# A change to a kernel

A Trainium2 kernel in Tile for eight cores. Each change is traced through the code before it is run; then its result is given, and at the end why.

## The inputs

From the reference program:

~~~python
kernel_name = 'mk_hybrid_d1_jaxref_r8_67a14b'
~~~

The reference program's inputs, by name, type and shape, before any split over the cores:

~~~text
L0_attn_a_x: bfloat16 [2, 2048, 128]
L0_attn_a_norm_w: bfloat16 [128]
L0_attn_a_in_proj_w: bfloat16 [772, 128]
L0_attn_a_conv_w: bfloat16 [256, 4]
L0_attn_a_conv_b: bfloat16 [256]
L0_attn_a_A_log: bfloat16 [4]
L0_attn_a_D: bfloat16 [4]
L0_attn_a_dt_bias: bfloat16 [4]
L0_attn_a_out_proj_w: bfloat16 [128, 256]
L0_attn_b_Wq: bfloat16 [128, 128]
L0_attn_b_Wk: bfloat16 [128, 128]
L0_attn_b_Wv: bfloat16 [128, 128]
L0_attn_b_Wo: bfloat16 [128, 128]
L0_ffn_norm_g: bfloat16 [128]
L0_ffn_norm_b: bfloat16 [128]
L0_ffn_slot_g: bfloat16 [128]
L0_ffn_slot_b: bfloat16 [128]
L0_ffn_scale: bfloat16 [1]
L0_ffn_slot_embeds: bfloat16 [16, 64, 128]
L0_ffn_Wg: bfloat16 [16, 128, 256]
L0_ffn_bg: bfloat16 [16, 256]
L0_ffn_Wu: bfloat16 [16, 128, 256]
L0_ffn_bu: bfloat16 [16, 256]
L0_ffn_Wd: bfloat16 [16, 256, 128]
L0_ffn_bd: bfloat16 [16, 128]
~~~

## The kernel

This version passes the check below.

~~~python
import numpy as np
import ml_dtypes
from concourse import masks, mybir
import concourse.bass as bass
A = mybir.ActivationFunctionType
O = mybir.AluOpType
AX = mybir.AxisListType
BF = mybir.dt.bfloat16
F32 = mybir.dt.float32
ALL8 = [list(range(8))]
EXPSET = "natural_log_exp_and_others"
NEGBIG = -30000.0
def input_shard_spec():
    e8 = ("core_a", "core_b", "hbm")
    return {
        "L0_attn_a_x": ("core_a", ("core_b", "hbm"), None),
        "L0_ffn_slot_embeds": (e8, None, None),
        "L0_ffn_Wg": (e8, None, None),
        "L0_ffn_bg": (e8, None),
        "L0_ffn_Wu": (e8, None, None),
        "L0_ffn_bu": (e8, None),
        "L0_ffn_Wd": (e8, None, None),
        "L0_ffn_bd": (e8, None),
    }
def _consts():
    k = np.arange(128)[:, None]
    t = np.arange(128)[None, :]
    cols = {}
    cols["tri"] = np.concatenate([(k <= t), np.ones((128, 384))], axis=1)
    cols["ntri"] = -1.0 * (k <= t)
    cols["suf"] = (k > t)
    cols["neg"] = NEGBIG * (k > t)
    cols["bmask"] = np.repeat((k // 8) == np.arange(16)[None, :], 9, axis=1)
    cols["tri64"] = ((k % 64) <= np.arange(64)[None, :])
    cols["hm"] = ((k // 8) % 4 == np.arange(4)[None, :])
    off, parts, at = {}, [], 0
    for n, v in cols.items():
        v = np.asarray(v, np.float32)
        off[n] = (at, v.shape[1])
        at += v.shape[1]
        parts.append(v)
    return np.concatenate(parts, axis=1).astype(ml_dtypes.bfloat16), off
def _sels():
    sel = np.zeros((4, 640))
    for i in range(4):
        sel[i, i * 128:(i + 1) * 128] = 1
    sel[0, 512:576] = 1
    sel[1, 576:640] = 1
    return sel.astype(ml_dtypes.bfloat16)
def _table():
    t = np.zeros((8, 36), np.float32)
    for p in range(8):
        q, b = p % 4, p // 4
        if q:
            t[p, p - 1] = 1
        for j in range(4):
            for i in range(4):
                t[p, 8 + j * 4 + i] = 1.0 if j < i < q else 0.0
            t[p, 24 + j] = 0.0 if j < q else NEGBIG
            t[p, 28 + j] = 1.0 if j < q else 0.0
    return t
def kernel(tc, ins, outs):
    nc = tc.nc
    V, S, G, P = nc.vector, nc.scalar, nc.gpsimd, nc.tensor
    out = outs[0]
    I = lambda n: ins["L0_" + n]
    cdata, coff = _consts()
    cdram = nc.inline_tensor(cdata, name="k_consts")
    sdram = nc.inline_tensor(_sels(), name="k_sels")
    tdram = nc.inline_tensor(_table(), name="k_table")
    pid = nc.partition_id()
    bat = pid // 4
    with (
        tc.sbuf_pool(name="sb", bufs=1) as sb,
        tc.manual_schedule(engines={mybir.EngineType.Activation}),
    ):
        pp = None
        cnt = [0]
        nb1 = [8]
        def T(shape, dt=BF, name=None):
            cnt[0] += 1
            return sb.tile(shape, dt, name=name or f"t{cnt[0]}")
        def PS1(shape, dt=F32):
            cnt[0] += 1
            return pp.tile(shape, dt, name=f"p{cnt[0]}", tag="b1", bufs=nb1[0])
        def PS2(shape, dt=F32):
            cnt[0] += 1
            return pp.tile(shape, dt, name=f"p{cnt[0]}", tag="b2", bufs=2)
        def PSA(shape=None):
            cnt[0] += 1
            return pp.tile([128, 512], F32, name=f"p{cnt[0]}", tag="acc", bufs=2)
        def PSL(shape, dt=F32):
            cnt[0] += 1
            return pp.tile(shape, dt, name=f"p{cnt[0]}", tag="L", bufs=4)
        mm = lambda o, l, r, s=True, e=True: P.matmul(o, lhsT=l, rhs=r, start=s, stop=e)
        def gather(dst, src, pattern="R p f -> S p R f", a2a=False):
            with tc.collective(replica_groups=ALL8, shared_outs=[dst], sems=1) as cc:
                kw = {"rearrange": pattern} if a2a else {"repeat": pattern}
                inc = cc.remote_dma_broadcast_einops(dst, src, remote_sem=cc.sems[0], **kw)
                cc.wait_inc(cc.sems[0], inc, acquire=[dst])
        x0 = T([128, 4, 128], BF, "x0")
        nc.sync.dma_start(out=x0[:], in_=I("attn_a_x")[0].rearrange("(p j) d -> p j d", p=128))
        win = T([128, 6, 128], BF, "win")
        nc.sync.dma_start(out=win[:], in_=I("attn_a_in_proj_w")[0:768, :].rearrange("(c p) d -> p c d", p=128))
        cst = T([128, cdata.shape[1]], BF, "cst")
        convw = T([128, 2, 4], BF, "convw")
        nc.sync.dma_start(out=convw[:], in_=I("attn_a_conv_w")[:, :].rearrange("(c p) k -> p c k", p=128))
        vec = T([128, 8], BF, "vec")
        def col(dst, src, q=nc.sync):
            q.dma_start(out=dst, in_=src)
        col(vec[:, 0:1], I("attn_a_norm_w")[:].unsqueeze(1))
        wdt = T([4, 128], BF, "wdt")
        nc.sync.dma_start(out=wdt[:], in_=I("attn_a_in_proj_w")[768:772, :])
        nc.sync.dma_start(out=cst[:], in_=cdram[:, :])
        alog = T([128, 3, 4], BF, "alog")
        col(alog[:, 0, :], I("attn_a_A_log")[:].unsqueeze(0).broadcast_to([128, 4]))
        col(alog[:, 1, :], I("attn_a_dt_bias")[:].unsqueeze(0).broadcast_to([128, 4]))
        S.preload_act_table_set(EXPSET)
        cb = T([128, 4], F32, "cb")
        E1, E2 = 1e-5, 1e-6
        for i, v in enumerate([E1, E1 * E2, E1 * E1, 0.0]):
            G.memset(cb[:, i:i + 1], v)
        idt = T([128, 128], BF, "idt")
        masks.make_identity(nc, idt[:])
        ident = idt[:]
        tbl = T([128, 36], F32, "tbl")
        G.dma_start(out=tbl[:], in_=tdram[bass.ds(pid, 1), :].broadcast_to([128, 36]))
        convb = T([128, 2], BF, "convb")
        col(convb[:], I("attn_a_conv_b")[:].rearrange("(c p) -> p c", p=128), G)
        se = T([128, 128], BF, "se")
        G.dma_start(out=se[:], in_=I("ffn_slot_embeds")[:, :, :].rearrange("e s d -> (e s) d"))
        col(vec[:, 3:4], I("ffn_slot_g")[:].unsqueeze(1), G)
        col(vec[:, 4:5], I("ffn_slot_b")[:].unsqueeze(1), G)
        col(vec[:, 5:6], I("ffn_scale")[:].unsqueeze(0).broadcast_to([128, 1]), G)
        col(alog[:, 2, :], I("attn_a_D")[:].unsqueeze(0).broadcast_to([128, 4]))
        wout = T([128, 256], BF, "wout")
        nc.sync.dma_start(out=wout[:], in_=I("attn_a_out_proj_w")[:, :])
        for i, n in enumerate(["ffn_norm_g", "ffn_norm_b"]):
            col(vec[:, 1 + i:2 + i], I(n)[:].unsqueeze(1))
        sels = T([4, 640], BF, "sels")
        nc.sync.dma_start(out=sels[:], in_=sdram[:, :])
        wg = T([128, 2, 256], BF, "wg")
        wu = T([128, 2, 256], BF, "wu")
        wd = T([128, 2, 2, 128], BF, "wd")
        nc.sync.dma_start(out=wg[:], in_=I("ffn_Wg")[:, :, :].rearrange("e d f -> d e f"))
        nc.sync.dma_start(out=wu[:], in_=I("ffn_Wu")[:, :, :].rearrange("e d f -> d e f"))
        nc.sync.dma_start(out=wd[:], in_=I("ffn_Wd")[:, :, :].rearrange("e (t p) o -> p e t o", p=128))
        bgu = T([4, 2, 128], BF, "bgu")
        nc.sync.dma_start(out=bgu[:, 0, :], in_=I("ffn_bg")[:, :].rearrange("e (t p) -> (e t) p", p=128))
        nc.sync.dma_start(out=bgu[:, 1, :], in_=I("ffn_bu")[:, :].rearrange("e (t p) -> (e t) p", p=128))
        bdr = T([2, 128], BF, "bdr")
        nc.sync.dma_start(out=bdr[:], in_=I("ffn_bd")[:, :])
        wqkvo = T([128, 4, 128], BF, "wqkvo")
        for i, n in enumerate("qkvo"):
            nc.sync.dma_start(out=wqkvo[:, i, :], in_=I("attn_b_W" + n)[:, :])
        K = {n: cst[:, a:a + w] for n, (a, w) in coff.items()}
        def stats_j(st, mv, xt, j):
            V.bn_stats(st[:, j, :], xt[:, j, :])
            V.bn_aggr(mv[:, j, :], st[:, j, :])
        def stats(xt):
            st = T([128, 4, 6], F32)
            mv = T([128, 4, 2], F32)
            for j in range(4):
                stats_j(st, mv, xt, j)
            return mv
        def rsq(var, n, mult, bias):
            ln = T([128, n], F32)
            r = T([128, n], F32)
            S.activation(ln[:], var, A.Ln, bias=bias, scale=mult)
            S.activation(r[:], ln[:], A.Exp, scale=-0.5)
            return r
        ALLE = {mybir.EngineType.DVE, mybir.EngineType.PE}
        nat = lambda ap: ap.rearrange("p (a b) -> p b a", b=4)
        def stats_pair(st, mv, xt, q, mid=lambda: None):
            for j in (2 * q, 2 * q + 1):
                V.bn_stats(st[:, j, :], xt[:, j, :])
                if j % 2 == 0:
                    mid()
            for j in (2 * q, 2 * q + 1):
                V.bn_aggr(mv[:, j, :], st[:, j, :])
        with (
            tc.psum_pool(name="ps1", bufs=1) as pp,
            tc.manual_schedule(engines=ALLE),
        ):
            wT = T([128, 4, 128], BF, "wT")
            wdtT = T([128, 4], BF, "wdtT")
            nwb = T([128, 1], F32, "nwb")
            nw = nwb[:]
            vf = T([128, 8], F32, "vf")
            cwf = T([128, 2, 4], F32, "cwf")
            cvf = T([128, 4], F32, "cvf")
            xnT = T([128, 515], BF, "xnT")
            xnt = xnT[:, 3:515]
            mv0 = stats(x0)
            r2 = rsq(mv0[:, :, 1], 4, 1.0 + E2, cb[:, 1:2])
            pw = PS1([128, 512], BF)
            for i, c in enumerate([0, 1, 4, 5]):
                P.transpose(pw[:, 128 * i:128 * i + 128], win[:, c, :], ident)
            pd = PS1([128, 4], BF)
            P.transpose(pd[:], wdt[:], ident[0:4, 0:4])
            pwm = PS1([128, 512])
            for _ in range(3):
                mm(pwm[:], ident, win[:, 0:4, :].rearrange("p c d -> p (c d)"))
            V.tensor_copy(cwf[:], convw[:])
            V.tensor_copy(nwb[:], vec[:, 0:1])
            nmr = T([128, 4], F32)
            xn = T([128, 4, 128], BF, "xn")
            px = [PS1([128, 4, 128]) for _ in range(2)]
            dg = T([128, 2, 4, 128], BF, "dg")
            wx = T([128, 2, 4, 128], BF, "wx")
            def dgk(c, k):
                V.tensor_scalar(dg[:, c, k, :], ident, cwf[:, c, k:k + 1], None, op0=O.mult)
                mm(px[c][:, k, :], win[:, 2 + c, :], dg[:, c, k, :])
            for k in range(3):
                dgk(0, k)
            V.scalar_tensor_tensor(nmr[:], mv0[:, :, 0], -1.0, r2[:], op0=O.mult, op1=O.mult)
            for j in (0, 2):
                V.tensor_scalar(xn[:, j, :], x0[:, j, :], mv0[:, j, 0:1], r2[:, j:j + 1], op0=O.subtract, op1=O.mult)
            for j in (1, 3):
                S.activation(xn[:, j, :], x0[:, j, :], A.Identity, bias=nmr[:, j:j + 1], scale=r2[:, j:j + 1])
            V.tensor_scalar(wT[:].rearrange("p a b -> p (a b)"), pw[:], nw, None, op0=O.mult)
            V.tensor_scalar(wdtT[:], pd[:], nw, None, op0=O.mult)
            dgk(0, 3)
            pt = PS1([128, 4, 128], BF)
            for j in (0, 2, 1, 3):
                P.transpose(pt[:, j, :], xn[:, j, :], ident)
            for _ in range(2):
                mm(pwm[:], ident, win[:, 0:4, :].rearrange("p c d -> p (c d)"))
            S.activation(wx[:, 0], px[0][:], A.Copy, scale=nw)
            hsend = T([128, 4], BF, "hsend")
            V.tensor_copy(hsend[:], pt[:, :, 127])
            hrec = T([128, 8, 4], BF, "hrec")
            with tc.high_priority():
                gather(hrec[:], hsend[:])
            V.tensor_copy(nat(xnt), pt[:])
            nA = T([128, 4], F32, "nA")
            S.activation(nA[:], alog[:, 0, :], A.Exp)
            r1 = rsq(mv0[:, :, 1], 4, 1.0, cb[:, 0:1])
            st = T([128, 6], F32)
            smv = T([128, 2], F32)
            V.bn_stats(st[:], se[:])
            V.bn_aggr(smv[:], st[:])
            sr = rsq(smv[:, 1:2], 1, 1.0, cb[:, 0:1])
            pdt = PS1([128, 4, 4])
            for j in range(4):
                mm(pdt[:, j, :], xnt[:, 128 * j:128 * j + 128], wdtT[:])
            pbt = PS1([128, 4, 128])
            for j in range(4):
                mm(pbt[:, j, :], xnt[:, 128 * j:128 * j + 128], wT[:, 2, :])
            u = T([128, 4, 4], F32)
            V.tensor_tensor(u[:], pdt[:], alog[:, 1, :].unsqueeze(1).broadcast_to([128, 4, 4]), op=O.add)
            ua = T([128, 4, 4], F32)
            S.activation(ua[:], u[:], A.Abs)
            S.activation(ua[:], ua[:], A.Exp, scale=-1.0)
            S.activation(ua[:], ua[:], A.Ln, bias=1.0)
            for k in range(2):
                dgk(1, k)
            hm1 = T([128, 3, 8], F32)
            V.tensor_tensor(hm1[:], hrec[:, :, 1:4].rearrange("p r f -> p f r"),
                            tbl[:, 0:8].unsqueeze(1).broadcast_to([128, 3, 8]), op=O.mult)
            hm2 = T([128, 3], F32)
            V.tensor_reduce(hm2[:], hm1[:], axis=AX.X, op=O.add)
            V.tensor_copy(xnT[:, 0:3], hm2[:])
            dt = T([128, 4, 4], F32, "dt")
            V.scalar_tensor_tensor(dt[:], u[:], 0.0, ua[:], op0=O.max, op1=O.add)
            a = T([128, 4, 4], BF, "a")
            V.scalar_tensor_tensor(a[:], dt[:], -1.0, nA[:].unsqueeze(1).broadcast_to([128, 4, 4]), op0=O.mult, op1=O.mult)
            abig = T([128, 16, 64], BF, "abig")
            G.tensor_copy(abig[:], a[:].rearrange("p j h -> p (j h)").unsqueeze(2).broadcast_to([128, 16, 64]))
            al = lambda j, c: abig[:, 4 * j + 2 * c:4 * j + 2 * c + 2, :].rearrange("p h d -> p (h d)")
            pxc = [PS1([128, 512]) for _ in range(2)]
            def conv(c):
                for k in (3, 2, 1, 0):
                    mm(pxc[c][:], wx[:, c, k, :], xnT[:, k:k + 512], k == 3, k == 0)
            conv(0)
            ones = K["tri"][:, 128:256]
            tri = K["tri"][:, 0:128]
            pW = PS1([128, 4, 4, 4])
            mm(pW[:], K["suf"], a[:].unsqueeze(2).broadcast_to([128, 4, 4, 4]), True, False)
            for m in range(1, 4):
                mm(pW[:, 0:m, m:4, :], ones, a[:, m, :].unsqueeze(1).unsqueeze(1).broadcast_to([128, m, 4 - m, 4]), False, m == 3)
            pT = PS1([128, 4])
            for j in range(4):
                mm(pT[:], ones, a[:, j, :], j == 0, j == 3)
            W = T([128, 4, 4, 4], F32, "W")
            S.activation(W[:], pW[:], A.Exp)
            for k in range(2, 4):
                dgk(1, k)
            V.tensor_scalar(wx[:, 1].rearrange("p k d -> p (k d)"), px[1][:].rearrange("p k d -> p (k d)"), nw, None, op0=O.mult)
            conv(1)
            V.tensor_copy(cvf[:, 0:2], convb[:])
            for hh in range(2):
                V.tensor_copy(cvf[64 * hh:64 * hh + 64, 2:4], alog[64 * hh:64 * hh + 64, 2, hh::2])
            rp = T([128, 4], F32)
            nm = T([128, 4], F32)
            V.tensor_scalar(rp[:], r1[:], 1.0, None, op0=O.add)
            V.scalar_tensor_tensor(nm[:], mv0[:, :, 0], -1.0, r1[:], op0=O.mult, op1=O.mult)
            xres = T([128, 4, 128], F32, "xres")
            for j in range(4):
                G.tensor_scalar(xres[:, j, :], x0[:, j, :], rp[:, j:j + 1], nm[:, j:j + 1], op0=O.mult, op1=O.add)
            Btok = T([128, 4, 128], BF, "Btok")
            V.tensor_copy(Btok[:], pbt[:])
            WD = T([128, 4, 4], F32, "WD")
            V.tensor_tensor(WD[:], W[:, :, 3, :], dt[:], op=O.mult)
            pb = PS1([128, 512])
            mm(pb[:], wT[:, 2, :], xnt)
            pc = PS1([128, 512])
            mm(pc[:], wT[:, 3, :], xnt)
            BT = T([128, 512], BF, "BT")
            CT = T([128, 512], BF, "CT")
            pz = [PS1([128, 512]) for _ in range(2)]
            for c in range(2):
                mm(pz[c][:], wT[:, c, :], xnt)
            spf = T([128, 132], F32, "spl")
            V.tensor_copy(spf[:, 128:132], pT[:])
            dD = T([128, 2, 128], BF, "dD")
            for c in range(2):
                V.tensor_scalar(dD[:, c, :], ident, cvf[:, 2 + c:3 + c], None, op0=O.mult)
            xcT = T([128, 2, 512], BF, "xcT")
            zs = T([128, 2, 512], BF, "zs")
            for c in range(2):
                S.activation(xcT[:, c, :], pxc[c][:], A.Silu, bias=cvf[:, c:c + 1])
            S.copy(CT[:], pc[:])
            for c in range(2):
                S.activation(zs[:, c, :], pz[c][:], A.Silu)
            S.preload_act_table_set(EXPSET)
            V.tensor_copy(vf[:, 1:6], vec[:, 1:6])
            seh = T([128, 128], BF)
            V.tensor_scalar(seh[:], se[:], smv[:, 0:1], sr[:], op0=O.subtract, op1=O.mult)
            sgb = T([128, 2], F32)
            V.scalar_tensor_tensor(sgb[:], vf[:, 3:5], -1.0, vf[:, 5:6].broadcast_to([128, 2]), op0=O.mult, op1=O.mult)
            pse = PS1([128, 128], BF)
            P.transpose(pse[:], seh[:], ident)
            seT1 = T([128, 128], BF, "seT1")
            V.tensor_scalar(seT1[:], pse[:], sgb[:, 0:1], sgb[:, 1:2], op0=O.mult, op1=O.add)
            seT = T([128, 8, 128], BF, "seT")
            gather(seT[:], seT1[:])
            V.tensor_copy(BT[:], pb[:])
            pxt = PS1([128, 4, 2, 128], BF)
            for c in range(2):
                for j in range(4):
                    P.transpose(pxt[:, j, c, :], xcT[:, c, 128 * j:128 * j + 128], ident)
            pG = PS1([128, 4, 128])
            pLs = {}
            def decay(j):
                pLs[j] = PS1([128, 4, 128])
                mm(pLs[j][:], K["ntri"], a[:, j, :].unsqueeze(2).broadcast_to([128, 4, 128]), True, False)
                mm(pLs[j][:], ident, K["neg"].unsqueeze(1).broadcast_to([128, 4, 128]), False, False)
                for h in range(4):
                    mm(pLs[j][:, h, :], a[:, j, h:h + 1].broadcast_to([128, 128]), tri, False, h == 3)
            for j in range(4):
                mm(pG[:, j, :], BT[:, 128 * j:128 * j + 128], CT[:, 128 * j:128 * j + 128])
            decay(0)
            pxv = pxt[:].rearrange("p j c (g d) -> p (j c g) d", g=2)
            dxe = T([128, 4, 4, 64], BF, "dxe")
            dtx = T([128, 4, 4, 64], BF, "dtx")
            pS = PS1([128, 256])
            for q in range(2):
                V.tensor_tensor(dxe[:, 2 * q:2 * q + 2].rearrange("p j h d -> p (j h) d"), pxv[:, 8 * q:8 * q + 8],
                                WD[:, 2 * q:2 * q + 2].rearrange("p j h -> p (j h)").unsqueeze(2).broadcast_to([128, 8, 64]), op=O.mult)
                for j in (2 * q, 2 * q + 1):
                    mm(pS[:], Btok[:, j, :], dxe[:, j].rearrange("p h d -> p (h d)"), j == 0, j == 3)
            Es = {0: T([128, 4, 128], BF)}
            S.activation(Es[0][:], pLs[0][:], A.Exp)
            S.copy(spf[:].bitcast(BF)[:, 0:256], pS[:])
            srf = T([128, 8, 132], F32, "srec")
            with tc.high_priority():
                gather(srf[:], spf[:])
            decay(1)
            W2 = T([128, 4, 4, 4], F32, "W2")
            srec = srf[:].bitcast(BF)
            V.tensor_tensor(dtx[:].rearrange("p j h d -> p (j h) d"), pxv,
                            dt[:].rearrange("p j h -> p (j h)").unsqueeze(2).broadcast_to([128, 16, 64]), op=O.mult)
            Gs = T([128, 4, 128], BF, "Gs")
            V.tensor_copy(Gs[:], pG[:])
            M = T([128, 4, 4, 128], BF, "M")
            Es[1] = T([128, 4, 128], BF)
            S.activation(Es[1][:], pLs[1][:], A.Exp)
            S.copy(W2[:], W[:])
            dxl = [T([128, j, 4, 64], BF, f"dxl{j}") for j in range(1, 4)]
            for j in range(1, 4):
                G.tensor_tensor(dxl[j - 1][:], dtx[:, 0:j], W2[:, 0:j, j - 1, :].unsqueeze(3).broadcast_to([128, j, 4, 64]), op=O.mult)
            for j in range(4):
                if j > 1:
                    Es[j] = T([128, 4, 128], BF)
                    S.activation(Es[j][:], pLs[j][:], A.Exp)
                V.tensor_tensor(M[:, j], Es[j][:], Gs[:, j, :].unsqueeze(1).broadcast_to([128, 4, 128]), op=O.mult)
                if j < 2:
                    decay(j + 2)
            Rz = T([128, 2, 512], BF, "Rz")
            Rc = T([128, 2, 512], BF, "Rc")
            for c in range(2):
                pR = PS1([128, 512])
                for j in range(4):
                    mm(pR[:, 128 * j:128 * j + 128], al(j, c), tri)
                S.activation(Rz[:, c, :], pR[:], A.Exp)
            Tl = srec[:, bass.ds(bat * 4, 4), 256:264].bitcast(F32)
            wm = T([128, 3, 4, 4], F32)
            V.tensor_tensor(wm[:], Tl.rearrange("p i h -> p h i").unsqueeze(1).broadcast_to([128, 3, 4, 4]),
                            tbl[:, 8:20].rearrange("p (j i) -> p j i", i=4).unsqueeze(2).broadcast_to([128, 3, 4, 4]), op=O.mult)
            wsum = T([128, 3, 4], F32)
            V.tensor_reduce(wsum[:], wm[:], axis=AX.X, op=O.add)
            V.tensor_tensor(wsum[:], wsum[:], tbl[:, 24:27].unsqueeze(2).broadcast_to([128, 3, 4]), op=O.add)
            wx3 = T([128, 3, 4], F32)
            S.activation(wx3[:], wsum[:], A.Exp)
            py = [PS1([128, 512]) for _ in range(2)]
            for c in range(2):
                mm(py[c][:], dD[:, c, :], xcT[:, c, :], True, False)
            for j in range(4):
                for h in range(4):
                    mm(py[h // 2][64 * (h % 2):64 * (h % 2) + 64, 128 * j:128 * j + 128], dtx[:, j, h, :], M[:, j, h, :], False, j == 3)
            for c in range(2):
                pR2 = PS1([128, 512])
                for j in range(4):
                    mm(pR2[:, 128 * j:512], al(j, c), K["tri"][:, 0:512 - 128 * j], j == 0, j == 3)
                S.activation(Rc[:, c, :], pR2[:], A.Exp)
            for c in range(2):
                G.tensor_tensor(Rc[:, c, :], Rc[:, c, :], zs[:, c, :], op=O.mult)
            V.tensor_tensor(Rz[:], Rz[:], zs[:], op=O.mult)
            hw = T([128, 3, 4, 64], BF)
            V.tensor_tensor(hw[:], srec[:, bass.ds(bat * 4, 3), 0:256].rearrange("p j (h d) -> p j h d", h=4),
                            wx3[:].unsqueeze(3).broadcast_to([128, 3, 4, 64]), op=O.mult)
            hin = T([128, 256], BF, "hin")
            hwf = hw[:].rearrange("p j h d -> p j (h d)")
            V.tensor_tensor(hin[:], hwf[:, 0, :], hwf[:, 1, :], op=O.add)
            V.tensor_tensor(hin[:], hin[:], hwf[:, 2, :], op=O.add)
            Hl = T([128, 3, 256], BF, "Hl")
            for q, js in enumerate(((1, 2), (3,))):
                pH = PS1([128, len(js), 256])
                for j in js:
                    for jj in range(j):
                        mm(pH[:, j - js[0], :], Btok[:, jj, :], dxl[j - 1][:, jj].rearrange("p h d -> p (h d)"), jj == 0, jj == j - 1)
                S.copy(Hl[:, js[0] - 1:js[-1], :], pH[:])
            po = PS1([128, 2, 128], BF)
            for c in range(2):
                P.transpose(po[:, c, :], wout[:, 128 * c:128 * c + 128], ident)
            woT = T([128, 2, 128], BF, "woT")
            S.copy(woT[:], po[:])
            ya = T([128, 2, 512], BF, "ya")
            yb = T([128, 2, 512], BF, "yb")
            yc = T([128, 2, 512], BF, "yc")
            G.memset(yb[:, :, 0:128], 0.0)
            for c in range(2):
                V.tensor_tensor(ya[:, c, :], py[c][:], zs[:, c, :], op=O.mult)
            for c in range(2):
                pyc = PS1([128, 512])
                mm(pyc[:], hin[:, 128 * c:128 * c + 128], CT[:])
                V.tensor_tensor(yc[:, c, :], pyc[:], Rc[:, c, :], op=O.mult)
            for c in range(2):
                pyl = PS1([128, 512])
                for j in range(1, 4):
                    mm(pyl[:, 128 * j:128 * j + 128], Hl[:, j - 1, 128 * c:128 * c + 128], CT[:, 128 * j:128 * j + 128])
                V.tensor_tensor(yb[:, c, 128:512], pyl[:, 128:512], Rz[:, c, 128:512], op=O.mult)
            va = T([128, 4, 16, 9], BF, "va")
            kvp = T([128, 4, 144], BF, "kvp")
            G.memset(va[:, :, :, 8:9], 1.0)
            G.memset(kvp[:, 0, :], 0.0)
            hmf = T([128, 4], F32)
            G.tensor_copy(hmf[:], K["hm"])
            pq = PS1([128, 4, 128], BF)
            for i in range(4):
                P.transpose(pq[:, i, :], wqkvo[:, i, :], ident)
            laT = T([128, 4, 128], BF, "laT")
            S.copy(laT[:], pq[:])
            lrow = T([128, 8], F32, "lrow")
            S.copy(lrow[:], tbl[:, 28:36])
            lmask = T([128, 3, 128], BF, "lmask")
            for r_ in range(3):
                G.tensor_scalar(lmask[:, r_, :], ident, lrow[:, r_:r_ + 1], None, op0=O.mult)
            pO = [PS1([128, 128]) for _ in range(4)]
            str4 = lambda t_, c, j: nat(t_[:, c, :])[:, j, :]
            for i, (s_, c) in enumerate((s_, c) for s_ in (ya, yc) for c in range(2)):
                for j in range(4):
                    mm(pO[j][:], str4(s_, c, j), woT[:, c, :], i == 0, False)
            x1 = T([128, 4, 128], F32, "x1")
            st1 = T([128, 4, 6], F32)
            mv1 = T([128, 4, 2], F32)
            def x1_out(q):
                for j in (2 * q, 2 * q + 1):
                    for c in range(2):
                        mm(pO[j][:], str4(yb, c, j), woT[:, c, :], False, c == 1)
                for j in (2 * q, 2 * q + 1):
                    V.tensor_tensor(x1[:, j, :], pO[j][:], xres[:, j, :], op=O.add)
                stats_pair(st1, mv1, x1, q)
            x1_out(0)
            x1_out(1)
            for _ in range(4):
                mm(PS1([128, 512])[:], ident, cst[:, 0:512])
        tri64 = K["tri64"]
        zrow = kvp[0:1, 0, 0:128]
        def warm(n, alloc=None):
            for _ in range(n):
                p = (alloc or PSA)([128, 512])
                mm(p[:], ident, cst[:, 0:512])
        def ln_pairs(xin, mv, emit_x, mult, bias, tag, half, nwarm, wide=True):
            xh = T([128, 4, 129], BF, tag + "xh")
            if wide:
                G.memset(xh[:, :, 128:129], 1.0)
            nmr = T([128, 4], F32)
            ln = T([128, 4], F32)
            r = T([128, 4], F32)
            pt = [PS1([128, 2, 128], BF) for _ in range(2)]
            sl = [slice(0, 2), slice(2, 4)]
            def rsq2(q):
                S.activation(ln[:, sl[q]], mv[:, sl[q], 1], A.Ln, bias=bias, scale=mult)
                S.activation(r[:, sl[q]], ln[:, sl[q]], A.Exp, scale=-0.5)
            def scale_act():
                V.scalar_tensor_tensor(nmr[:, 1:2], mv[:, 1:2, 0], -1.0, r[:, 1:2], op0=O.mult, op1=O.mult)
                S.activation(xh[:, 1, 0:128], xin[:, 1, :], A.Identity, bias=nmr[:, 1:2], scale=r[:, 1:2])
            def scale_dve(j):
                V.tensor_scalar(xh[:, j, 0:128], xin[:, j, :], mv[:, j, 0:1], r[:, j:j + 1], op0=O.subtract, op1=O.mult)
            emit_x(0)
            rsq2(0)
            emit_x(1, scale_act)
            rsq2(1)
            scale_dve(0)
            warm(nwarm)
            for j in (0, 1):
                P.transpose(pt[j // 2][:, j % 2, :], xh[:, j, 0:128], ident)
            evac, use = half(pt)
            evac(0)
            warm(1)
            for j in (2, 3):
                scale_dve(j)
                P.transpose(pt[j // 2][:, j % 2, :], xh[:, j, 0:128], ident)
            evac(1)
            for q in range(2):
                use(q)
            return xh
        def ffn(xin, mv, emit_x, tag, last=False):
            xaT = T([128, 512], BF, tag + "xaT")
            Ls, Pms, pTs, PTs, pDs = {}, {}, {}, {}, {}
            def half(pt):
                def evac_(q):
                    o, i_ = xaT[:, 256 * q:256 * q + 256], pt[q][:].rearrange("p b a -> p (b a)")
                    if q:
                        V.tensor_scalar(o, i_, vf[:, 1:2], vf[:, 2:3], op0=O.mult, op1=O.add)
                    else:
                        S.activation(o, i_, A.Identity, scale=vf[:, 1:2], bias=vf[:, 2:3])
                def use(q):
                    for t in range(4):
                        if not q:
                            Ls[t] = PSL([128, 512])
                        mm(Ls[t][:, 256 * q:256 * q + 256], seT[:, t, :], xaT[:, 256 * q:256 * q + 256])
                return evac_, use
            xh = ln_pairs(xin, mv, emit_x, 1.0 + E1, cb[:, 2:3], tag, half, 5 if last else 4)
            snf = T([128, 8, 66], F32, tag + "snd")
            snd = snf[:].bitcast(BF)
            seF = seT[:].rearrange("p a b -> p (a b)")
            def logit(t):
                Ls[t] = PSL([128, 512])
                mm(Ls[t][:], seT[:, t, :], xaT[:])
            def copyPT(t):
                PTs[t] = sb.tile([128, 4, 128], BF, name=f"PT{tag}{t}", tag="PT", bufs=3)
                V.tensor_copy(PTs[t][:], pTs[t][:])
            def disp(t):
                q, i = t // 2, t % 2
                if i == 0:
                    pDs[q] = PSA()[:, 0:258].rearrange("p (i f) -> p i f", i=2)
                for j in range(4):
                    mm(pDs[q][:, i, :], PTs[t][:, j, :], xh[:, j, :], j == 0, j == 3)
            def evac(q):
                e = S.copy
                e(snd[:, 2 * q:2 * q + 2, 0:128], pDs[q][:, :, 0:128])
                e(snf[:, 2 * q:2 * q + 2, 64:65], pDs[q][:, :, 128:129])
            den = T([128, 4], F32)
            ngh = T([128, 4, 2], F32)
            ng = T([128, 4], F32)
            dnh = T([128, 4, 2], F32)
            CTk = T([128, 8, 4, 128], BF, tag + "CTk")
            pL, Cm, pC = {}, {}, {}
            def c_logit(j):
                for i in range(2):
                    c_half(j, i)
            def c_half(j, i):
                pL[j, i] = PSL([128, 512])
                mm(pL[j, i][:], xaT[:, 128 * j:128 * j + 128], seF[:, 512 * i:512 * i + 512])
            def c_maxh(j, i, e=V):
                e.tensor_reduce(ngh[:, j, i:i + 1], pL[j, i][:], axis=AX.X, op=O.min)
            def c_max(j, e=V):
                c_maxh(j, 0, e)
                c_maxh(j, 1, e)
                c_ng(j, e)
            def c_ng(j, e=V):
                e.tensor_tensor(ng[:, j:j + 1], ngh[:, j, 0:1], ngh[:, j, 1:2], op=O.min)
            def c_exp(j, *hs):
                if j not in Cm:
                    Cm[j] = sb.tile([128, 8, 128], BF, name=f"Cm{tag}{j}", tag="Cm", bufs=2)
                for i in hs or (0, 1):
                    S.activation(Cm[j][:, 4 * i:4 * i + 4, :].rearrange("p a b -> p (a b)"), pL[j, i][:], A.Exp, bias=ng[:, j:j + 1],
                                 scale=-1.0, accum_out=dnh[:, j, i:i + 1])
            def c_tr(j):
                pC[j] = PS1([128, 8, 128], BF)
                for t in range(8):
                    P.transpose(pC[j][:, t, :], Cm[j][:, t, :], ident)
            def c_out(j, e):
                (S.copy if e is S else e.tensor_copy)(CTk[:, :, j, :], pC[j][:])
            for s in range(10):
                if s < 8:
                    V.tensor_reduce(snf[:, s, 65:66], Ls[s][:], axis=AX.X, op=O.min)
                    Pms[s] = sb.tile([128, 512], BF, name=f"Pm{tag}{s}", tag="Pm", bufs=3)
                    S.activation(Pms[s][:], Ls[s][:], A.Exp, bias=snf[:, s, 65:66], scale=-1.0)
                if s >= 4 and s % 2 == 0:
                    evac(s // 2 - 2)
                if s >= 2:
                    copyPT(s - 2)
                    disp(s - 2)
                if s + 4 < 8:
                    logit(s + 4)
                elif s in (6, 8):
                    c_half(0, s // 2 - 3)
                if s < 8:
                    pTs[s] = PS1([128, 4, 128], BF)
                    for j in range(4):
                        P.transpose(pTs[s][:, j, :], Pms[s][:, 128 * j:128 * j + 128], ident)
            for i in range(2):
                c_maxh(0, i)
            c_ng(0)
            evac(3)
            c_logit(1)
            c_exp(0)
            rf = T([128, 8, 66], F32, tag + "rcv")
            gather(rf[:], snf[:], "R p S f -> S p R f", True)
            rcv = rf[:].bitcast(BF)
            c_max(1)
            c_exp(1, 0)
            warm(2)
            c_logit(2)
            c_maxh(2, 0)
            c_tr(0)
            warm(4)
            nM = T([128, 2], F32)
            nmv = rf[:, :, 65].rearrange("p (b r) -> p b r", b=2)
            V.tensor_reduce(nM[:], nmv, axis=AX.X, op=O.min)
            w = T([128, 2, 4], F32)
            V.tensor_tensor(w[:], nM[:].unsqueeze(2).broadcast_to([128, 2, 4]), nmv, op=O.subtract)
            S.activation(w[:], w[:], A.Exp)
            c_exp(1, 1)
            c_maxh(2, 1)
            c_ng(2)
            c_exp(2)
            S.preload_act_table_set("gelu_and_others")
            c_tr(1)
            warm(3)
            ws = T([128, 2, 4], F32)
            V.tensor_tensor(ws[:], w[:], rf[:, :, 64].rearrange("p (b r) -> p b r", b=2), op=O.mult)
            dn = T([128, 2], F32)
            V.tensor_reduce(dn[:], ws[:], axis=AX.X, op=O.add)
            V.reciprocal(dn[:], dn[:])
            wn = T([128, 2, 4], F32)
            V.tensor_tensor(wn[:], w[:], dn[:].unsqueeze(2).broadcast_to([128, 2, 4]), op=O.mult)
            rw = T([128, 2, 4, 128], BF, tag + "rw")
            pSl = [PSA()[:, 0:128], PSL([128, 512])[:, 0:128]]
            for b in range(2):
                for r_ in range(4):
                    (G if b and r_ == 3 else V).tensor_scalar(rw[:, b, r_, :], ident, wn[:, b, r_:r_ + 1], None, op0=O.mult)
                    mm(pSl[b], rcv[:, 4 * b + r_, 0:128], rw[:, b, r_, :], r_ == 0, r_ == 3)
            sT = T([128, 2, 2, 64], BF, tag + "sT")
            pg = PSA()[:].rearrange("p (a b) -> p a b", a=4)
            pu = PSL([128, 512])[:].rearrange("p (a b) -> p a b", a=4)
            c_half(3, 0)
            mm(pg, bgu[:, 0, :], sels[0:4, 0:512], True, False)
            mm(pu, bgu[:, 1, :], sels[0:4, 0:512], True, False)
            for b in range(2):
                o, i_ = sT[:, :, b, :], pSl[b].rearrange("p (e s) -> p e s", e=2)
                V.tensor_scalar(o, i_, vf[:, 1:2], vf[:, 2:3], op0=O.mult, op1=O.add)
            for p_, w_ in ((pg, wg), (pu, wu)):
                for e in range(2):
                    for f in range(2):
                        mm(p_[:, 2 * e + f, :], w_[:, e, 128 * f:128 * f + 128], sT[:, e].rearrange("p b s -> p (b s)"), False, e + f == 2)
            ga = T([128, 4, 128], BF, tag + "ga")
            hh = T([128, 4, 128], BF, tag + "hh")
            pe = [PSA()[:, 0:128], PSL([128, 512])[:, 0:128]]
            for b in range(2):
                mm(pe[b], sels[0:2, 512:640], bdr[:], True, False)
            warm(2, PS1)
            rden = T([128, 4], F32)
            def c_den(s):
                V.tensor_tensor(den[:, s], dnh[:, s, 0], dnh[:, s, 1], op=O.add)
                V.reciprocal(rden[:, s], den[:, s])
            c_out(0, V)
            c_out(1, V)
            for e in range(2):
                sl = slice(2 * e, 2 * e + 2)
                S.activation(ga[:, sl, :], pg[:, sl, :], A.Gelu)
                V.tensor_tensor(hh[:, sl, :], ga[:, sl, :], pu[:, sl, :], op=O.mult)
                for b in range(2):
                    for f in range(2):
                        mm(pe[b][64 * e:64 * e + 64, :], hh[:, 2 * e + f, 64 * b:64 * b + 64], wd[:, e, f, :], False, f == 1)
            eo = T([128, 2, 4, 128], BF, tag + "eo")
            V.tensor_copy(eo[:, 0], pe[0].unsqueeze(1).broadcast_to([128, 4, 128]))
            S.preload_act_table_set(EXPSET)
            S.copy(eo[:, 1], pe[1].unsqueeze(1).broadcast_to([128, 4, 128]))
            ea = T([128, 8, 128], BF, tag + "ea")
            gather(ea[:], eo[:].rearrange("p b r d -> p (b r) d"), "R p S f -> S p R f", True)
            c_half(3, 1)
            c_max(3)
            c_tr(2)
            warm(4)
            c_exp(3)
            c_out(2, V)
            c_den(slice(0, 3))
            xo = T([128, 4, 128], BF if last else F32, tag + "xo")
            st = T([128, 4, 6], F32)
            mvo = T([128, 4, 2], F32)
            pX = {}
            def out_x(q, mid=None):
                for j in (2 * q, 2 * q + 1):
                    pX[j] = PSL([128, 128])
                    for t in range(8):
                        mm(pX[j][:], CTk[:, t, j, :], ea[:, t, :], t == 0, t == 7)
                if q == 0:
                    c_tr(3)
                else:
                    c_den(slice(3, 4))
                for j in (2 * q, 2 * q + 1):
                    V.scalar_tensor_tensor(xo[:, j, :], pX[j][:], rden[:, j:j + 1], xin[:, j, :], op0=O.mult, op1=O.add)
                    if j == 1:
                        c_out(3, V)
                if last:
                    return xo
                else:
                    stats_pair(st, mvo, xo, q, mid or (lambda: None))
            return xo, mvo, out_x
        fin = [T([128, 8, 256], BF, f"fin{q}") for q in range(2)]
        ov = out.rearrange("b t d -> (b t d)").rearrange("(r p j d) -> p r (j d)", r=8, p=128, j=4)
        def finish(out_x):
            with tc.collective(replica_groups=ALL8, shared_outs=[f[:] for f in fin], sems=2) as cc:
                inc = []
                for q in range(2):
                    xo = out_x(q)
                    inc.append(cc.remote_dma_broadcast_einops(
                        fin[q][:], xo[:, 2 * q:2 * q + 2, :].rearrange("p a b -> p (a b)"), remote_sem=cc.sems[q], repeat="R p f -> S p R f"))
                for q in range(2):
                    cc.wait_inc(cc.sems[q], inc[q], acquire=[fin[q][:]])
            for q in range(2):
                for h, q_ in enumerate((nc.sync, nc.scalar)):
                    q_.dma_start(out=ov[:, 4 * h:4 * h + 4, 256 * q:256 * q + 256], in_=fin[q][:, 4 * h:4 * h + 4, :])
        def linattn(xin, mv, emit_x):
            xT = T([128, 512], BF, "laxT")
            def half(pt):
                def evac_(q):
                    (V.tensor_copy if q else S.copy)(nat(xT[:])[:, 2 * q:2 * q + 2], pt[q][:])
                return evac_, lambda q: None
            ln_pairs(xin, mv, emit_x, 1.0, cb[:, 0:1], "la", half, 5, False)
            pf, ex, rl, ft = {}, {}, {}, {}
            for i in (1, 0):
                pf[i] = PSL([128, 512])
                mm(pf[i][:], laT[:, i, :], xT[:])
            pv = PS1([128, 4, 128])
            for j in range(4):
                mm(pv[:, j, :], xT[:, 128 * j:128 * j + 128], laT[:, 2, :])
            pN = [PSA() for _ in range(2)]
            no = lambda j: pN[j // 2][:, 144 * (j % 2):144 * (j % 2) + 144]
            for i in range(2):
                mm(pN[i][:, 0:288], zrow, cst[0:1, 0:288], True, False)
            for i in (1, 0):
                rl[i] = T([128, 512], F32)
                ex[i] = T([128, 512], BF)
                if i:
                    S.activation(rl[i][:], pf[i][:], A.Relu, scale=-1.0)
                    S.activation(ex[i][:], rl[i][:], A.Exp, scale=-1.0)
                else:
                    V.tensor_scalar(rl[i][:], pf[i][:], 0.0, None, op0=O.min)
                    S.activation(ex[i][:], rl[i][:], A.Exp)
                ft[i] = T([128, 512], BF)
            kT, qT = ft[1], ft[0]
            warm(2, PSL)
            V.tensor_copy(va[:, :, :, 0:8], pv[:].rearrange("p j (h e) -> p j h e", h=16))
            V.scalar_tensor_tensor(kT[:], pf[1][:], 0.0, ex[1][:], op0=O.max, op1=O.add)
            vaf = va[:].rearrange("p j h e -> p j (h e)")
            pk = PS1([128, 512], BF)
            for j in range(4):
                P.transpose(pk[:, 128 * j:128 * j + 128], kT[:, 128 * j:128 * j + 128], ident)
            ktok = T([128, 4, 128], BF, "ktok")
            S.copy(ktok[:].rearrange("p a b -> p (a b)"), pk[:])
            V.scalar_tensor_tensor(qT[:], pf[0][:], 0.0, ex[0][:], op0=O.max, op1=O.add)
            bm = K["bmask"]
            pKV = PS1([128, 144])
            for j in range(4):
                mm(pKV[:], ktok[:, j, :], vaf[:, j, :], j == 0, j == 3)
            qe = T([128, 4, 512], BF, "qe")
            for hh in range(3):
                V.tensor_scalar(qe[:, hh, :], qT[:], hmf[:, hh:hh + 1], None, op0=O.mult)
            S.activation(qe[:, 3, :], qT[:], A.Copy, scale=hmf[:, 3:4])
            kvs = T([128, 144], BF, "kvs")
            V.tensor_tensor(kvs[:], pKV[:], bm, op=O.mult)
            kvr = T([128, 8, 144], BF, "kvr")
            gather(kvr[:], kvs[:])
            At = [T([128, 4, 2, 4, 64], BF, f"At{j}") for j in range(2)]
            tri8 = tri64.unsqueeze(1).broadcast_to([128, 8, 64])
            pAs = {}
            def intra_a(q):
                pA = [PSL([128, 2, 4, 64]) for _ in range(4)]
                pAs[q] = pA
                for b_ in range(2):
                    for c in range(2):
                        lo = 128 * (2 * q + b_) + 64 * c
                        for g in range(4):
                            mm(pA[g][64 * c:64 * c + 64, b_], kT[32 * g:32 * g + 32, lo:lo + 64], qe[32 * g:32 * g + 32, :, lo:lo + 64])
            def intra_m(q, between):
                pa = [p_[:].rearrange("p b h t -> p (b h) t") for p_ in pAs[q]]
                ag = [At[q][:, g].rearrange("p b h t -> p (b h) t") for g in range(4)]
                for g in (1, 2, 3):
                    S.copy(ag[g], pa[g])
                G.tensor_tensor(ag[1], ag[1], tri8, op=O.mult)
                V.tensor_tensor(ag[0], pa[0], tri8, op=O.mult)
                between()
                for g in (2, 3):
                    V.tensor_tensor(ag[g], ag[g], tri8, op=O.mult)
            def intra_b(j):
                for h in range(16):
                    for c in range(2):
                        s = slice(64 * c, 64 * c + 64)
                        mm(no(j)[s, 9 * h:9 * h + 9], At[j // 2][s, h // 4, j % 2, h % 4, :], va[s, j, h, :], False, False)
            def inter(j):
                mm(no(j), qT[:, 128 * j:128 * j + 128], kvp[:, j, :], False, False)
            def inter_half(j):
                mm(no(j)[64:128, :], qT[:, 128 * j + 64:128 * j + 128], kvh[:, j, :], False, False)
            def inter_core(j):
                mm(no(j), qT[:, 128 * j:128 * j + 128], kvb[:], False, j % 2 == 1)
            pP = PS1([128, 3, 144])
            pH = [None, None]
            kvh = T([128, 4, 144], BF, "kvh")
            def half(i):
                pH[i] = PS1([128, 2, 144])
                for b in range(2):
                    mm(pH[i][:, b, :], ktok[0:64, 2 * i + b, :], vaf[0:64, 2 * i + b, :])
            def half_mask(i):
                V.tensor_tensor(kvh[:, 2 * i:2 * i + 2, :], pH[i][:], bm.unsqueeze(1).broadcast_to([128, 2, 144]), op=O.mult)
            intra_a(0)
            for j in range(1, 4):
                for jj in range(j):
                    mm(pP[:, j - 1, :], ktok[:, jj, :], vaf[:, jj, :], jj == 0, jj == j - 1)
            half(0)
            intra_m(0, lambda: V.tensor_tensor(kvp[:, 1:4, :], pP[:], bm.unsqueeze(1).broadcast_to([128, 3, 144]), op=O.mult))
            half_mask(0)
            for j in (1, 2, 3):
                inter(j)
            intra_a(1)
            half(1)
            intra_m(1, lambda: half_mask(1))
            intra_b(0)
            intra_b(1)
            pB = PS1([128, 144])
            for r_ in range(3):
                mm(pB[:], lmask[:, r_, :], kvr[:, bass.ds(bat * 4 + r_, 1), :].rearrange("p a b -> p (a b)"), r_ == 0, r_ == 2)
            kvb = T([128, 144], BF, "kvb")
            S.copy(kvb[:], pB[:])
            for j in (0, 1):
                inter_half(j)
            for j in (0, 1):
                inter_core(j)
            for j in (2, 3):
                intra_b(j)
            for j in (2, 3):
                inter_half(j)
                inter_core(j)
            rd = T([128, 4, 16], F32)
            ot = T([128, 4, 128], BF, "ot")
            oT = T([128, 512], BF, "oT")
            for a_ in range(2):
                nv = pN[a_][:, 0:288].rearrange("p (b h e) -> p b h e", b=2, h=16)
                sl = slice(2 * a_, 2 * a_ + 2)
                V.tensor_scalar(rd[:, sl, :], nv[:, :, :, 8], 1e-8, None, op0=O.add)
                V.reciprocal(rd[:, sl, :], rd[:, sl, :])
                pt2 = PS1([128, 256], BF)
                for b_ in range(2):
                    j = 2 * a_ + b_
                    V.tensor_tensor(ot[:, j, :].rearrange("p (h e) -> p h e", h=16), nv[:, b_, :, 0:8],
                                    rd[:, j, :].unsqueeze(2).broadcast_to([128, 16, 8]), op=O.mult)
                    P.transpose(pt2[:, 128 * b_:128 * b_ + 128], ot[:, j, :], ident)
                S.copy(oT[:, 256 * a_:256 * a_ + 256], pt2[:])
            x3 = T([128, 4, 128], F32, "x3")
            st = T([128, 4, 6], F32)
            mvo = T([128, 4, 2], F32)
            def out_x(q, mid=None):
                for j in (2 * q, 2 * q + 1):
                    pY = PSL([128, 128])
                    mm(pY[:], nat(oT[:])[:, j, :], laT[:, 3, :])
                    V.tensor_tensor(x3[:, j, :], pY[:], xin[:, j, :], op=O.add)
                stats_pair(st, mvo, x3, q, mid or (lambda: None))
            return x3, mvo, out_x
        nb1[0] = 2
        with (
            tc.psum_pool(name="ps2", bufs=1) as pp,
            tc.manual_schedule(engines=ALLE),
        ):
            y = ffn(x1, mv1, lambda q, mid=None: mid and mid(), "f1")
            y = linattn(*y)
            _, _, fo = ffn(*y, "f2", last=True)
            finish(fo)
~~~

## The check

Each version is built for the chip and then run in the instruction-level simulator with its race detector on. The run must end, and the outputs must be finite and agree with the reference within bounds. A version can fail by a data race, a semaphore race, a deadlock, NaN or inf, wrong values, a read of memory that it has not written, or a refusal by the build. The simulator fills memory that was never written with NaN and refuses most reads of bytes that still belong to an earlier tile. Tile gives a tile its slot at its first write; tiles of one tag take their slots in the order in which the code first writes them, while other ready work may be reordered; a deadlock over slots is found when the kernel is built. The race detector takes semaphore waits and drains, with what follows from them, as order. Queue order serves between TensorE's matmuls and transposes, except in the row-tile case below; on another engine it does not order a compute instruction's write after an earlier compute instruction's read, whatever the distance. It also counts as data races, when nothing orders them, two engines on one PSUM bank and 32-partition quadrant, reads included; two matmuls from different row tiles of one tiling mode into one bank and quadrant; and two Pool instructions in which different Q7 cores both read or both write the same 16 partitions, the cores being counted from each operand's start partition. A wait on an engine's compute instruction covers its earlier compute instructions. Most reads of SBUF or PSUM bytes last written under another tensor's name are refused, padding included.

## Change 1, to the kernel above

~~~diff
--- before.py
+++ after.py
@@ -566,6 +566,7 @@
             den = T([128, 4], F32)
             ngh = T([128, 4, 2], F32)
             ng = T([128, 4], F32)
+            ng0 = T([128, 2], F32)
             dnh = T([128, 4, 2], F32)
             CTk = T([128, 8, 4, 128], BF, tag + "CTk")
             pL, Cm, pC = {}, {}, {}
@@ -604,6 +605,8 @@
                     evac(s // 2 - 2)
                 if s >= 2:
                     copyPT(s - 2)
+                    if s in (7, 8):
+                        V.tensor_reduce(ng0[:, s - 7:s - 6], pL[0, 0][:, 256 * s - 1792:256 * s - 1536], axis=AX.X, op=O.min)
                     disp(s - 2)
                 if s + 4 < 8:
                     logit(s + 4)
@@ -613,8 +616,8 @@
                     pTs[s] = PS1([128, 4, 128], BF)
                     for j in range(4):
                         P.transpose(pTs[s][:, j, :], Pms[s][:, 128 * j:128 * j + 128], ident)
-            for i in range(2):
-                c_maxh(0, i)
+            c_maxh(0, 1)
+            V.tensor_tensor(ngh[:, 0, 0:1], ng0[:, 0:1], ng0[:, 1:2], op=O.min)
             c_ng(0)
             evac(3)
             c_logit(1)
@@ -626,7 +629,7 @@
             c_exp(1, 0)
             warm(2)
             c_logit(2)
-            c_maxh(2, 0)
+            c_max(2)
             c_tr(0)
             warm(4)
             nM = T([128, 2], F32)
@@ -636,8 +639,6 @@
             V.tensor_tensor(w[:], nM[:].unsqueeze(2).broadcast_to([128, 2, 4]), nmv, op=O.subtract)
             S.activation(w[:], w[:], A.Exp)
             c_exp(1, 1)
-            c_maxh(2, 1)
-            c_ng(2)
             c_exp(2)
             S.preload_act_table_set("gelu_and_others")
             c_tr(1)
@@ -673,7 +674,7 @@
             pe = [PSA()[:, 0:128], PSL([128, 512])[:, 0:128]]
             for b in range(2):
                 mm(pe[b], sels[0:2, 512:640], bdr[:], True, False)
-            warm(2, PS1)
+            warm(1, PS1)
             rden = T([128, 4], F32)
             def c_den(s):
                 V.tensor_tensor(den[:, s], dnh[:, s, 0], dnh[:, s, 1], op=O.add)
@@ -687,6 +688,7 @@
                 for b in range(2):
                     for f in range(2):
                         mm(pe[b][64 * e:64 * e + 64, :], hh[:, 2 * e + f, 64 * b:64 * b + 64], wd[:, e, f, :], False, f == 1)
+            c_maxh(3, 0)
             eo = T([128, 2, 4, 128], BF, tag + "eo")
             V.tensor_copy(eo[:, 0], pe[0].unsqueeze(1).broadcast_to([128, 4, 128]))
             S.preload_act_table_set(EXPSET)
@@ -694,7 +696,8 @@
             ea = T([128, 8, 128], BF, tag + "ea")
             gather(ea[:], eo[:].rearrange("p b r d -> p (b r) d"), "R p S f -> S p R f", True)
             c_half(3, 1)
-            c_max(3)
+            c_maxh(3, 1)
+            c_ng(3)
             c_tr(2)
             warm(4)
             c_exp(3)
@@ -851,35 +854,46 @@
                 inter_half(j)
             for j in (0, 1):
                 inter_core(j)
-            for j in (2, 3):
-                intra_b(j)
-            for j in (2, 3):
-                inter_half(j)
-                inter_core(j)
             rd = T([128, 4, 16], F32)
             ot = T([128, 4, 128], BF, "ot")
             oT = T([128, 512], BF, "oT")
-            for a_ in range(2):
+            x3 = T([128, 4, 128], F32, "x3")
+            st = T([128, 4, 6], F32)
+            mvo = T([128, 4, 2], F32)
+            pt2 = {}
+            def normalize(a_):
                 nv = pN[a_][:, 0:288].rearrange("p (b h e) -> p b h e", b=2, h=16)
                 sl = slice(2 * a_, 2 * a_ + 2)
                 V.tensor_scalar(rd[:, sl, :], nv[:, :, :, 8], 1e-8, None, op0=O.add)
                 V.reciprocal(rd[:, sl, :], rd[:, sl, :])
-                pt2 = PS1([128, 256], BF)
                 for b_ in range(2):
                     j = 2 * a_ + b_
                     V.tensor_tensor(ot[:, j, :].rearrange("p (h e) -> p h e", h=16), nv[:, b_, :, 0:8],
                                     rd[:, j, :].unsqueeze(2).broadcast_to([128, 16, 8]), op=O.mult)
-                    P.transpose(pt2[:, 128 * b_:128 * b_ + 128], ot[:, j, :], ident)
-                S.copy(oT[:, 256 * a_:256 * a_ + 256], pt2[:])
-            x3 = T([128, 4, 128], F32, "x3")
-            st = T([128, 4, 6], F32)
-            mvo = T([128, 4, 2], F32)
-            def out_x(q, mid=None):
-                for j in (2 * q, 2 * q + 1):
+            def turn(a_):
+                pt2[a_] = PS1([128, 256], BF)
+                for b_ in range(2):
+                    P.transpose(pt2[a_][:, 128 * b_:128 * b_ + 128], ot[:, 2 * a_ + b_, :], ident)
+                S.copy(oT[:, 256 * a_:256 * a_ + 256], pt2[a_][:])
+            def project(a_, mid=lambda: None):
+                for j in (2 * a_, 2 * a_ + 1):
                     pY = PSL([128, 128])
                     mm(pY[:], nat(oT[:])[:, j, :], laT[:, 3, :])
                     V.tensor_tensor(x3[:, j, :], pY[:], xin[:, j, :], op=O.add)
-                stats_pair(st, mvo, x3, q, mid or (lambda: None))
+                stats_pair(st, mvo, x3, a_, mid)
+            normalize(0)
+            intra_b(2)
+            turn(0)
+            intra_b(3)
+            project(0)
+            for j in (2, 3):
+                inter_half(j)
+                inter_core(j)
+            normalize(1)
+            turn(1)
+            def out_x(q, mid=None):
+                if q:
+                    project(1, mid or (lambda: None))
             return x3, mvo, out_x
         nb1[0] = 2
         with (
~~~

### Trace

1. The hunks, in order.
 - `ng0 = T([128, 2], F32)`: a new SBUF tile in each ffn.
 - Slot loop: at s 7 and 8 a VectorE min over half of `pL[0, 0]` (tag L) goes into `ng0`.
 - After the loop: `c_maxh(0, 0)` becomes a combine of the two `ng0` columns into `ngh[:, 0, 0:1]`.
 - `c_max(2)` stands where `c_maxh(2, 0)` was; the later `c_maxh(2, 1)` and `c_ng(2)` go.
 - `warm(1, PS1)`: one b1 allocation fewer.
 - `c_maxh(3, 0)` moves ahead of `eo`; `c_maxh(3, 1)` and `c_ng(3)` follow `c_half(3, 1)`.
 - linattn tail: split into `normalize`, `turn`, `project`; `project(0)` now runs before `turn(1)`. `oT`, `x3`, `st`, `mvo`, `pN`, tags b1 and L are touched. `out_x(0)` does nothing; `out_x(1)` projects pair 1.

2. `ng0` slices. At s = 7, 256·7 − 1792 = 0 and 1792 − 1536 = 256: columns 0:256 into `ng0[:, 0:1]`. At s = 8: columns 256:512 into `ng0[:, 1:2]`. Both columns are written before the combine. `pL[0, 0]` is written by `c_half(0, 0)` at s = 6, one trip earlier. The input is one fp32 PSUM operand and the output is SBUF, legal for VectorE. While s = 8 reads it, `c_half(0, 1)` fills another L tile, hence another bank.

3. Do the L slots still turn over? The first writes are Ls0..Ls7, pL00, pL01, pL10, pL11, pL20, pL21. pL00 takes Ls4's slot, last read at s = 4. pL20 and pL21 take those of pL00 and pL01, released by `c_exp(0)`, which is issued before `c_logit(2)`. `c_max(2)` therefore reads two tiles that `c_logit(2)` has already written; nothing in it waits on `c_exp(1, 1)`. `ng[:, 2:3]` is ready before `c_exp(2)`.

4. Can `c_maxh(3, 0)` stall VectorE? `c_half(3, 0)` is issued before `mm(pg, ...)` and takes the slot of pL11, freed by `c_exp(1, 1)`. That ScalarE instruction comes earlier and needs only logits of token block 1. `c_half(3, 1)` then takes `pSl[1]`'s slot, freed by the `sT` evacuation. No cycle arises.

5. `warm(1, PS1)`: b1 has two slots in ps2. The order is pC0, pC1, warm, pC2, pC3. The warm tile takes pC0's slot after `c_out(0, V)`; pC2 takes a slot freed by the warm matmul or by `c_out(1, V)`. Those copies need only finished transposes, so TensorE's wait ends. pC3 finds a slot too: the one that pC2 did not take is free by then.

6. Linattn: `normalize(0)` reads `pN[0]`. The last writes there are `inter_core(0)` and `inter_core(1)`, both ahead of it; `j % 2 == 1` closes the bank. `intra_b(2)` and `intra_b(3)` write `pN[1]`, a separate one-bank tile, so VectorE's reads do not share a bank with those matmuls. `ot[:, 0]` and `ot[:, 1]` are complete before `turn(0)` transposes them.

7. `turn(0)` writes `pt2[0]` and then `S.copy(oT[:, 256 * a_:256 * a_ + 256], ...)` with a_ = 0: columns 0..255 of `oT`. Columns 256..511 are written only by `turn(1)`.

8. Does `project(0)` stay inside columns 0..255? It runs `mm(pY[:], nat(oT[:])[:, j, :], laT[:, 3, :])` for j = 0, 1. `nat` is `ap.rearrange("p (a b) -> p b a", b=4)`: the column is 4a + b with a = 0..127. For j = 0 the columns are 0, 4, ..., 252, 256, ..., 508; for j = 1 they are 1, 5, ..., 253, 257, ..., 509. In each, a = 64..127 falls in 256..511. So half of the stationary operand comes from the part that `turn(1)` has yet to write.

9. Could an earlier line have filled those columns? `oT = T([128, 512], BF, "oT")` is allocated just above, linattn is called once, and no memset touches `oT`. The only writer is `turn`. The layout is genuine: `nat(xT[:])[:, 2 * q:2 * q + 2]` writes with stride 4, so `xT` is in token order and pair 0 of the residual (tokens 4p + 0, 4p + 1) needs all four 128-token blocks.

10. Could Tile's dependency handling reorder `turn(1)` ahead? The code issues `project(0)` first, then the `inter_half`/`inter_core` pairs, `normalize(1)` and `turn(1)`. The later copy into columns 256..511 is a write after the matmul's read and must wait for it. TensorE, VectorE and ScalarE are also under `manual_schedule`. The read precedes the write on every schedule.

11. The effect: the tag of `oT` is its own name in a pool with bufs=1, so the bytes are fresh and hold the NaN fill. Output rows 64..127 of `pY` take NaN, then `x3[:, 0:2]`, `mvo` and the second ffn. The primary event is a read of never-written bytes.

12. `project(1)` through `out_x(1)` runs after `turn(1)` and reads a full `oT`. With `out_x(0)` empty, `mv[:, 0:2]` comes from `project(0)`'s `stats_pair`, issued earlier; that ordering is sound, though the values are already spoiled.

13. Weighing: the ffn hunks hold on slots, operands and order. The linattn reordering reads half of `oT` before any write, certain on every schedule, and neither a slot deadlock nor a build rule was found to come before it. The forecast is a failure by reading unwritten memory; NaN in the output would be its consequence.

Verdict before the run: it reads memory that it has not written, or goes out of bounds (chance of passing: 3 in 100).

### Result

The version read memory that it had not written, or went out of bounds.

~~~text
concourse.bass_interp.WorkerFailure: Worker process crashed during simulation: 1 (exit code 1), 3 (exit code 1), 4 (exit code 1), 5 (exit code 1), 6 (exit code 1), 7 (exit code 1)
Worker 1 raised RuntimeError: Attempt to read data for sbuf tensor oT_1295 (id: 178) accessed memory that's partially uninitialized
(The other workers' errors are in this exception's `raised`, and on stderr.)
~~~

## Trying a fix

Step 8 found it: worker 1's `oT_1295`, reported "partially uninitialized", is linattn's `oT`, whose upper half `project(0)` reads too early. A repair must put both `turn` copies ahead of every projection. Moving `project(0)` behind `turn(1)` does so and keeps the early `normalize(0)` and `turn(0)`.

~~~diff
--- before.py
+++ after.py
@@ -886,5 +886,4 @@
             turn(0)
             intra_b(3)
-            project(0)
             for j in (2, 3):
                 inter_half(j)
@@ -892,4 +891,5 @@
             normalize(1)
             turn(1)
+            project(0)
             def out_x(q, mid=None):
                 if q:
~~~

All 512 columns of `oT` are then written before the stride-4 reads, and `project(0)` still precedes `rsq2(0)` of the second ffn. The order of first writes in tag L stays `pY` for tokens 0 to 3, and b1 keeps its order too. `pN[0]` is complete before `normalize(0)` and shares no bank with `pN[1]`. The remaining risk is a second fault in the ffn hunks, which f1 ran through before the message on at least worker 1; their slots and operands recount cleanly. Chance of passing: 91 in 100.

The patched version passed the check.

The pass confirms that the read of unwritten `oT` columns is gone and that no second fault stood behind it in the simulator; the patched version was not run on a chip. The patch cures the fault. Of the change it takes back only the place of `project(0)` ahead of the `inter_half`/`inter_core` pairs, `normalize(1)` and `turn(1)`. By the code, the call could equally stand in `out_x(0)`. The ffn hunks passed together, so none is proven alone.

## Why change 1 failed

A matmul operand must be fully written over the columns that its access pattern names; that is the check's rule on unwritten memory, and the columns follow from `nat`. Before the change the projection stood in `out_x`, called after the loop that copied both halves.

A chip would be harmed too: by the code, the matmul would consume whatever SBUF held in the unwritten columns, and rows 64..127 of `pY` for j = 0 and 1 would be wrong (not run).

The trace in hindsight. The forecast was right. Step 8 decided it, by expanding `nat` into columns 4a + b. Step 9 closed the alternatives, with no memset and no other writer of `oT`, and step 10 ruled out a rescue by reordering.

The refusal came at the read, so the spread of NaN through `x3` in step 11 was not run. The pass of the patched version, which keeps the score-reduction changes and the early `normalize(0)` and `turn(0)`, bears out the conclusions of steps 2 to 6 for the simulator: the `ng0` slices, the L and b1 slot turnover, the earlier `c_maxh(3, 0)` and the early normalisation. It settles nothing about the chip.

To carry over. When a consumer is moved between two half-writes of a buffer, expand its access pattern into actual columns: a strided view such as `nat` over four interleaved tokens can need both halves for any one index.
